# A change to a kernel

A Trainium2 kernel in raw Bass. Each change is traced through the code before it is run; then its result is given, and at the end why.

## The inputs

From the reference program:

~~~python
kernel_name = 'mk_xattn_ffn_d1_seqx_r8_a1cd44'
~~~

The reference program's inputs, by name, type and shape:

~~~text
x: float32 [8, 128, 128]
ctx_2048: float32 [8, 120, 256]
mask_BxS2_if0: int32 [8, 120]
L0_xattn_W_in: float32 [128, 128]
L0_xattn_b_in: float32 [128]
L0_xattn_g_res: float32 [128]
L0_xattn_g_init: float32 [256]
L0_ffn_Wr: float32 [8, 128]
L0_ffn_Wg: float32 [8, 512, 128]
L0_ffn_Wu: float32 [8, 512, 128]
L0_ffn_Wd: float32 [8, 128, 512]
~~~

## The kernel

This version passes the check below. Parts that the changes do not touch are left out, as marked.

~~~python
from contextlib import ExitStack
import numpy as np
import concourse.bass as bass
from concourse import mybir
ALU = mybir.AluOpType
ACT = mybir.ActivationFunctionType
F32 = mybir.dt.float32
F32R = mybir.dt.float32r
BF16 = mybir.dt.bfloat16
I32 = mybir.dt.int32
AX_X = mybir.AxisListType.X
P = 128
B = 8
S = 128
D = 128
CW = 256
PL = 120
E = 8
F = 512
FC = F // P
HALVES = 2
HB = B // HALVES
HT = HB * S
UNITS = HALVES * FC
RING = 4
AHEAD = UNITS
LEAD = 2
HID = 2
LN_EPS = 1e-5
RMS_EPS = 1e-5
F32_EPS = float(np.finfo(np.float32).eps)
LOW = -3.0e38
C_DECAY, C_DESC, C_ALL = 0, D, D + E
def build(nc, x, ctx_in, mask_t, consts, w_in_t, b_in, g_res, g_init, w_router_t, w_experts, out_t):
    with ExitStack() as stack:
        def sb(name, shape, dt=F32):
            return stack.enter_context(nc.sbuf_tensor(name, shape, dt))
        def psum(name):
            return stack.enter_context(nc.psum_tensor(name, [P, 512], F32))
        def sem(name):
            return stack.enter_context(nc.semaphore(name))
        ps_g = [psum(f"ps_g{i}") for i in range(2)]
        ps_u = [psum(f"ps_u{i}") for i in range(2)]
        ps_x = [psum(f"ps_x{i}") for i in range(2)]
        ps_out = [psum(f"ps_out{i}") for i in range(2)]
        x_sb = sb("x_sb", [P, B, D])
        x_t = sb("x_t", [P, B * S])
        ctx_sb = sb("ctx_sb", [PL, B, CW])
        ctx_sq = sb("ctx_sq", [PL, B, CW])
        patch = sb("patch", [PL, B, D])
        ctx_ss = sb("ctx_ss", [PL, B])
        ctx_ms = sb("ctx_ms", [PL, B])
        ctx_rms = sb("ctx_rms", [PL, B])
        con = sb("con", [P, C_ALL])
        ones = sb("ones", [P, P])
        ident = sb("ident", [P, P])
# ... lines 57 to 62 left out
        seq_rows = sb("seq_rows", [B, B, PL], BF16)
        seq_cols = sb("seq_cols", [PL, B, B], BF16)
        expert_rows = sb("expert_rows", [2 * E, E, P])
        row_pick = sb("row_pick", [2 * E, 2, P], F32R)
        w_in_sb = sb("w_in_sb", [P, D])
        w_in_g = sb("w_in_g", [P, D])
        w_in_c = sb("w_in_c", [P, D])
        g_res_sb = sb("g_res_sb", [P, 1])
        b_in_sb = sb("b_in_sb", [1, D])
        g_init_sb = sb("g_init_sb", [P, D])
        w_router = sb("w_router", [P, E])
        half_neg = sb("half_neg", [P, 8])
        mask_i = sb("mask_i", [PL, B], I32)
        mask_f = sb("mask_f", [PL, B])
# ... lines 77 to 79 left out
        bound = sb("bound", [B, S])
        plug = sb("plug", [B, S])
        plug_b = sb("plug_b", [B, S], BF16)
        pick = sb("pick", [PL, B * S])
        mix = sb("mix", [PL, B, S])
        stats = sb("stats", [P, 2, B, 6])
        mv = sb("mv", [P, 2, B, 2])
        var_e = sb("var_e", [P, 2, B])
        rstd = sb("rstd", [P, 2, B])
        x_h = sb("x_h", [P, B, D])
        x1 = sb("x1", [P, B, D])
        xr = sb("xr", [P, B, D])
        xr_t = sb("xr_t", [P, B * S])
        xr_hi = sb("xr_hi", [P, B * S], F32R)
        xr_lo = sb("xr_lo", [P, B * S], F32R)
# ... lines 95 to 101 left out
        both = sb("both", [P, B, E])
# ... lines 103 to 125 left out
        y_sb = sb("y_sb", [P, B * S])
        decay = con[0:PL, C_DECAY:C_DECAY + PL]
# ... lines 128 to 130 left out
        con_in = sem("con_in")
        mask_in = sem("mask_in")
        win_in = sem("win_in")
        router_in = sem("router_in")
        bias_in = sem("bias_in")
        ginit_in = sem("ginit_in")
# ... lines 137 to 140 left out
        pool_step = sem("pool_step")
        ident_ready = sem("ident_ready")
        tri_ready = sem("tri_ready")
        iota_ready = sem("iota_ready")
        seq_ready = sem("seq_ready")
        win_ready = sem("win_ready")
        winc_ps = sem("winc_ps")
        winc_ready = sem("winc_ready")
        ss_ready = sem("ss_ready")
        rms_ready = sem("rms_ready")
        patch_ready = sem("patch_ready")
        maskf_ready = sem("maskf_ready")
# ... lines 153 to 157 left out
        pick_ready = sem("pick_ready")
        mix_ps = sem("mix_ps")
# ... lines 160 to 167 left out
        x1_ready = sem("x1_ready")
# ... lines 169 to 171 left out
        xrhi_ready = sem("xrhi_ready")
        xrlo_ready = sem("xrlo_ready")
# ... lines 174 to 181 left out
        rowpick_ready = sem("rowpick_ready")
# ... lines 183 to 195 left out
        hidlo_done = sem("hidlo_done")
        down_done = sem("down_done")
        out_done = sem("out_done")
        y_ready = sem("y_ready")
        def cols(h):
            return slice(h * HT, (h + 1) * HT)
        def seqs(h):
            return slice(h * HB, (h + 1) * HB)
        def loads(e, s):
            return 8 * (e - s) + 16
        block = stack.enter_context(nc.Block())
        @block.sync
        def _(sp):
            xv = x.rearrange("b s d -> s b d")
            cv = ctx_in.rearrange("b p c -> p b c")
            sp.dma_start(mask_i[:], mask_t).then_inc(mask_in, 16)
            sp.dma_start(x_sb[:, seqs(0), :], xv[:, seqs(0), :]).then_inc(x_in[0], 16)
            sp.dma_start(ctx_sb[:, seqs(0), :], cv[:, seqs(0), :]).then_inc(ctx_half[0], 16)
            sp.dma_start(x_sb[:, seqs(1), :], xv[:, seqs(1), :]).then_inc(x_in[1], 16)
            sp.dma_start(ctx_sb[:, seqs(1), :], cv[:, seqs(1), :]).then_inc(ctx_half[1], 16)
            sp.dma_start(con[:], consts).then_inc(con_in, 16)
            sp.dma_start(w_router[:], w_router_t).then_inc(router_in, 16)
            for s in range(2):
                sp.dma_start(wg_raw[:, s, :], w_experts[s, :, 0:F]).then_inc(wg_loaded[s], 16)
                sp.dma_start(wud_raw[:, s, :], w_experts[s, :, F:3 * F]).then_inc(wud_loaded[s], 16)
            with sp.Fori(0, E // 2 - 1) as i:
                e = i * 2
                for s in range(2):
                    nxt = w_experts[bass.ds(e + s + 2, 1)].rearrange("a p n -> (a p) n")
                    sp.wait_ge(wghi_ready, e + s + 1)
                    sp.wait_ge(wglo_ready, e + s + 1)
                    sp.dma_start(wg_raw[:, s, :], nxt[:, 0:F]).then_inc(wg_loaded[s], 16)
                    sp.wait_ge(wudhi_ready, e + s + 1)
                    sp.wait_ge(wudlo_ready, e + s + 1)
                    sp.dma_start(wud_raw[:, s, :], nxt[:, F:3 * F]).then_inc(wud_loaded[s], 16)
            for h in range(HALVES):
                sp.wait_ge(y_ready, h + 1)
                sp.dma_start(out_t[h], y_sb[:, cols(h)]).then_inc(stored, 16)
            sp.wait_ge(stored, 16 * HALVES)
        @block.gpsimd
        def _(pool):
            steps = [0]
            def chain(ins):
                steps[0] += 1
                ins.then_inc(pool_step, 1)
                pool.wait_ge(pool_step, steps[0])
            nc.gpsimd.memset(half_neg[:], -0.5)
            nc.gpsimd.memset(ones[:], 1.0)
            nc.gpsimd.memset(seq_cols[:], 0.0)
            nc.gpsimd.memset(seq_rows[:], 0.0)
            chain(nc.gpsimd.memset(expert_rows[:], 0.0))
            nc.gpsimd.affine_select(out=tri[:], in_=ones[0:PL, 0:PL], compare_op=ALU.is_ge, fill=0.0, base=0,
                                    pattern=[[1, PL]], channel_multiplier=-1).then_inc(tri_ready, 1)
            nc.gpsimd.affine_select(out=ident[:], in_=ones[:], compare_op=ALU.is_equal, fill=0.0, base=0,
                                    pattern=[[-1, P]], channel_multiplier=1).then_inc(ident_ready, 1)
            nc.gpsimd.iota(t1_i[:], pattern=[[1, S]], base=1, channel_multiplier=0)
            nc.gpsimd.iota(p1_i[:], pattern=[[0, 1]], base=1, channel_multiplier=1).then_inc(iota_ready, 1)
            nc.gpsimd.memset(seq_cols[:].rearrange("p b m -> p (b m)")[:, 0:B * B:B + 1], 1.0)
            nc.gpsimd.affine_select(out=seq_rows[:], in_=seq_rows[:], compare_op=ALU.not_equal, fill=1.0, base=0,
                                    pattern=[[-1, B], [0, PL]], channel_multiplier=1).then_inc(seq_ready, 1)
            pool.wait_ge(ident_ready, 1)
            nc.gpsimd.tensor_scalar(centre[:], ident[:], 1.0, -1.0 / D, ALU.mult, ALU.add)
            pool.wait_ge(win_in, 32)
            nc.gpsimd.tensor_tensor(w_in_g[:], w_in_sb[:], g_res_sb[:].to_broadcast([P, D]), ALU.mult
                                    ).then_inc(win_ready, 1)
            def power(stage, h):
                pool.wait_ge(var_ready, HALVES * stage + h + 1)
                nc.gpsimd.tensor_tensor(rstd[:, stage, seqs(h)], var_e[:, stage, seqs(h)],
                                        half_neg[:, 0:HB], ALU.pow).then_inc(rstd_ready, 1)
            power(0, 0)
            chain(nc.gpsimd.affine_select(out=expert_rows[:], in_=expert_rows[:], compare_op=ALU.not_equal, fill=1.0,
                                          base=0, pattern=[[-1, E], [0, P]], channel_multiplier=1))
            chain(nc.gpsimd.affine_select(out=expert_rows[:], in_=expert_rows[:], compare_op=ALU.not_equal, fill=1.0,
                                          base=-E, pattern=[[-1, E], [0, P]], channel_multiplier=1))
            nc.gpsimd.tensor_copy(row_pick[:, 0, :], expert_rows[:, 0, :]).then_inc(rowpick_ready, 1)
            power(0, 1)
            pool.wait_ge(ginit_in, 16)
            for h in range(HALVES):
                pool.wait_ge(ctx_half[h], 16)
                nc.gpsimd.tensor_tensor(patch[:, seqs(h), :], ctx_sb[:, seqs(h), 0:D],
                                        g_init_sb[0:PL, :].rearrange("p (a d) -> p a d", a=1
                                                                     ).to_broadcast([PL, HB, D]),
                                        ALU.mult).then_inc(patch_ready, 1)
            pool.wait_ge(ss_ready, B)
            chain(nc.gpsimd.tensor_scalar(ctx_ms[:], ctx_ss[:], 1.0 / CW, RMS_EPS, ALU.mult, ALU.add))
            nc.gpsimd.tensor_tensor(ctx_rms[:], ctx_ms[:], half_neg[0:PL, 0:B], ALU.pow).then_inc(rms_ready, 1)
            def low_gate(e, s):
                pool.wait_ge(wghi_ready, e + 1)
                nc.gpsimd.tensor_tensor(wg_lo[:, s, :], wg_raw[:, s, :], wg_hi[:, s, :].bitcast(F32), ALU.subtract
                                        ).then_inc(wglo_ready, 1)
            def low_updown(e, s):
                pool.wait_ge(wudhi_ready, e + 1)
                nc.gpsimd.tensor_tensor(wud_lo[:, s, :], wud_raw[:, s, :], wud_hi[:, s, :].bitcast(F32), ALU.subtract
                                        ).then_inc(wudlo_ready, 1)
            def low_scaled(e, s, h):
                pool.wait_ge(xshi_ready, HALVES * e + h + 1)
                nc.gpsimd.tensor_tensor(xs_lo[:, s, cols(h)], xs[:, s, cols(h)], xs_hi[:, s, cols(h)].bitcast(F32),
                                        ALU.subtract).then_inc(xslo_ready, 1)
            def expert(e, s, last):
                t = 1 - s
                if not (last and s == 1):
                    rows = expert_rows[:, e + 1, :] if isinstance(e, int) else \
                        expert_rows[:, bass.ds(e + 1, 1), :].rearrange("k a p -> k (a p)")
                    if not isinstance(e, int) or e > 0:
                        pool.wait_ge(spread_ps, HALVES * e)
                    nc.gpsimd.tensor_copy(row_pick[:, t, :], rows).then_inc(rowpick_ready, 1)
                    low_updown(e + 1, t)
                    low_scaled(e + 1, t, 0)
                    low_scaled(e + 1, t, 1)
                if not last:
                    low_gate(e + 2, s)
# ... lines 307 to 319 left out
        def _(act):
            act.dma_start(w_in_sb[:], w_in_t).then_inc(win_in, 16)
            act.dma_start(g_res_sb[:], g_res).then_inc(win_in, 16)
            act.dma_start(b_in_sb[:], b_in).then_inc(bias_in, 16)
            act.dma_start(g_init_sb[:], g_init.to_broadcast([P, D])).then_inc(ginit_in, 16)
            def squares(h):
                act.wait_ge(ctx_half[h], 16)
                for b in range(h * HB, (h + 1) * HB):
                    nc.scalar.activation(ctx_sq[:, b, :], ctx_sb[:, b, :], ACT.Square, accum_out=ctx_ss[:, b:b + 1]
                                         ).then_inc(ss_ready, 1)
            def copy_xt(h):
                act.wait_ge(xt_ps, h + 1)
                nc.scalar.activation(x_t[:, cols(h)], ps_x[h][:], ACT.Copy).then_inc(xt_ready, 1)
            copy_xt(0)
            act.wait_ge(winc_ps, 1)
            nc.scalar.activation(w_in_c[:], ps_out[1][:, 0:D], ACT.Copy).then_inc(winc_ready, 1)
            squares(0)
            copy_xt(1)
            squares(1)
            def round_gate(e, s):
                act.wait_ge(wg_loaded[s], loads(e, s))
                nc.scalar.activation(wg_hi[:, s, :], wg_raw[:, s, :], ACT.Copy).then_inc(wghi_ready, 1)
            def round_updown(e, s):
                act.wait_ge(wud_loaded[s], loads(e, s))
                nc.scalar.activation(wud_hi[:, s, :], wud_raw[:, s, :], ACT.Copy).then_inc(wudhi_ready, 1)
            round_gate(0, 0)
            round_gate(1, 1)
            round_updown(0, 0)
            for h in range(HALVES):
                act.wait_ge(xrt_ps, h + 1)
                nc.scalar.activation(xr_t[:, cols(h)], ps_g[h][:], ACT.Copy).then_inc(xrt_ready, 1)
                act.wait_ge(xrt_ready, h + 1)
                nc.scalar.activation(xr_hi[:, cols(h)], xr_t[:, cols(h)], ACT.Copy).then_inc(xrhi_ready, 1)
            def relu(n, g, fresh):
                act.wait_ge(g_done, n + 1)
                if not fresh:
                    act.wait_ge(hid_done, n - AHEAD + 1)
                nc.scalar.activation(relu_g[:, g % AHEAD, :], ps_g[g % 2][:], ACT.Relu).then_inc(relu_done, 1)
            def high(n, g, fresh):
                act.wait_ge(hid_done, n + 1)
                if not fresh:
                    act.wait_ge(down_done, n - RING + 1)
                nc.scalar.activation(hid_hi[:, g % RING, :], hid[:, g % HID, :], ACT.Copy).then_inc(hidhi_done, 1)
            def round_scaled(e, s, h):
                act.wait_ge(xs_ready, HALVES * e + h + 1)
                nc.scalar.activation(xs_hi[:, s, cols(h)], xs[:, s, cols(h)], ACT.Copy).then_inc(xshi_ready, 1)
            relu(0, 0, True)
            act.wait_ge(lgm_ready, 1)
            nc.scalar.activation(ex[:], lgm[:], ACT.Exp).then_inc(ex_ready, 1)
            for n in range(1, 3):
                relu(n, n, True)
            act.wait_ge(top2_ready, 1)
            nc.scalar.activation(ex2[:], top[:, 1, :], ACT.Exp).then_inc(ex2_ready, 1)
            for n in range(3, 7):
                relu(n, n, True)
            act.wait_ge(weight_ps, 1)
            nc.scalar.activation(weight_t[:, cols(0)], ps_x[0][0:2 * E, :], ACT.Copy).then_inc(weightt_ready, 1)
            relu(7, 7, True)
            round_scaled(0, 0, 0)
            round_scaled(0, 0, 1)
            high(0, 0, True)
            def expert(e, s, first, last):
                for u in range(UNITS):
                    k = UNITS * e + u
                    if not (last and s == 1 and u == UNITS - 1):
                        high(k + 1, u + 1, first and s == 0 and u + 1 < RING)
                    if not (last and s == 1):
                        relu(k + AHEAD, u, False)
                        if u == 1:
                            if not (first and s == 0):
                                act.wait_ge(down_done, UNITS * e)
                            round_updown(e + 1, 1 - s)
                        if u in (3, 5):
                            round_scaled(e + 1, 1 - s, (u - 3) // 2)
                    if u == 4 and not last:
                        act.wait_ge(g_done, UNITS * (e + 1))
                        round_gate(e + 2, s)
            for s in range(2):
# ... lines 398 to 404 left out
        def _(dve):
            steps = [0]
            def step(ins):
                steps[0] += 1
                ins.then_inc(dve_step, 1)
                return steps[0]
            def chain(ins):
                dve.wait_ge(dve_step, step(ins))
            def row_stats(src, stage, h):
                for j in range(h * HB, (h + 1) * HB):
                    last = nc.vector.bn_stats(stats[:, stage, j, :], src[:, j, :])
                return step(last)
            def moments(stage, h, stats_at):
                dve.wait_ge(dve_step, stats_at)
                for j in range(h * HB, (h + 1) * HB):
                    last = nc.vector.bn_aggr(mv[:, stage, j, :], stats[:, stage, j, :])
                chain(last)
                scale, shift = (1.0 + RMS_EPS, RMS_EPS * LN_EPS) if stage == 0 else (1.0, LN_EPS)
                nc.vector.tensor_scalar(var_e[:, stage, seqs(h)], mv[:, stage, seqs(h), 1], scale, shift,
                                        ALU.mult, ALU.add).then_inc(var_ready, 1)
            dve.wait_ge(iota_ready, 1)
            nc.vector.tensor_copy(t1[:], t1_i[:])
            step(nc.vector.tensor_copy(p1[:], p1_i[:]))
            dve.wait_ge(mask_in, 16)
            nc.vector.tensor_copy(mask_f[:], mask_i[:]).then_inc(maskf_ready, 1)
            dve.wait_ge(csum_ready, 1)
            chain(nc.vector.tensor_scalar(wrap[:], ps_u[0][0:PL, 0:B], 0.5, float(S), ALU.is_lt, ALU.mult))
            chain(nc.vector.tensor_tensor(bpos[:], ps_u[0][0:PL, 0:B], wrap[:], ALU.add))
            for h in range(HALVES):
                nc.vector.tensor_tensor(hit[:, seqs(h), :],
                                        t1[:].rearrange("p (a t) -> p a t", a=1).to_broadcast([PL, HB, S]),
                                        bpos[:, seqs(h)].rearrange("p (b a) -> p b a", a=1).to_broadcast([PL, HB, S]),
                                        ALU.is_equal).then_inc(hit_ready, 1)
            dve.wait_ge(x_in[0], 16)
            at0 = row_stats(x_sb, 0, 0)
            moments(0, 0, at0)
            dve.wait_ge(count_ready, 1)
            chain(nc.vector.tensor_scalar(bound[:], ps_u[1][0:B, 0:S], 1.0, None, ALU.min))
            chain(nc.vector.tensor_tensor_scan(plug[:], ones[0:B, 0:S], bound[:], 0.0, ALU.mult, ALU.add))
            nc.vector.tensor_scalar(plug_b[:], plug[:], 1.0, float(PL), ALU.max, ALU.min).then_inc(plug_ready, 1)
            dve.wait_ge(x_in[1], 16)
            at1 = row_stats(x_sb, 0, 1)
            for h in range(HALVES):
                dve.wait_ge(plug_bc, h + 1)
                nc.vector.tensor_scalar(pick[:, cols(h)], ps_out[h][0:PL, :], p1[:], None, ALU.is_equal
                                        ).then_inc(pick_ready, 1)
            moments(0, 1, at1)
            def add_projection(h):
                dve.wait_ge(rstd_ready, h + 1)
                dve.wait_ge(proj_ps, h + 1)
                for j in range(HB):
                    b = h * HB + j
                    last = nc.vector.scalar_tensor_tensor(x_h[:, b, :], ps_g[h][:, j * D:(j + 1) * D],
                                                          rstd[:, 0, b:b + 1], x_sb[:, b, :], ALU.mult, ALU.add)
                last.then_inc(xh_ready, 1)
            def scale_mix(h):
                dve.wait_ge(rms_ready, 1)
                dve.wait_ge(mix_ps, h + 1)
                nc.vector.tensor_tensor(mix[:, seqs(h), :], ps_u[h][0:PL, :].rearrange("p (b t) -> p b t", b=HB),
                                        ctx_rms[:, seqs(h)].rearrange("p (b a) -> p b a", a=1
                                                                      ).to_broadcast([PL, HB, S]),
                                        ALU.mult).then_inc(mix_ready, 1)
            def add_depooled(h):
                dve.wait_ge(depool_ps, h + 1)
                dve.wait_ge(xh_ready, h + 1)
                nc.vector.tensor_tensor(x1[:, seqs(h), :], x_h[:, seqs(h), :],
                                        ps_x[h][:].rearrange("p (b d) -> p b d", b=HB), ALU.add
                                        ).then_inc(x1_ready, 1)
                dve.wait_ge(x1_ready, h + 1)
            def normalise(h):
                dve.wait_ge(rstd_ready, HALVES + h + 1)
                for j in range(h * HB, (h + 1) * HB):
                    last = nc.vector.tensor_scalar(xr[:, j, :], x1[:, j, :], mv[:, 1, j, 0:1], rstd[:, 1, j:j + 1],
                                                   ALU.subtract, ALU.mult)
                last.then_inc(xr_ready, 1)
            add_projection(0)
            scale_mix(0)
            scale_mix(1)
            add_projection(1)
            add_depooled(0)
            at0 = row_stats(x1, 1, 0)
            moments(1, 0, at0)
            add_depooled(1)
            at1 = row_stats(x1, 1, 1)
            moments(1, 1, at1)
            normalise(0)
            normalise(1)
            for h in range(HALVES):
                dve.wait_ge(xrhi_ready, h + 1)
                nc.vector.tensor_tensor(xr_lo[:, cols(h)], xr_t[:, cols(h)], xr_hi[:, cols(h)].bitcast(F32),
                                        ALU.subtract).then_inc(xrlo_ready, 1)
            def wide(v):
                return v.rearrange("p (b a) -> p b a", a=1).to_broadcast([P, B, E])
            logits = ps_u[0][:, 0:B * E].rearrange("p (b e) -> p b e", b=B)
            dve.wait_ge(con_in, 16)
            dve.wait_ge(logits_ps, 1)
            chain(nc.vector.reduce_max(top[:, 0, :], logits, AX_X))
            nc.vector.tensor_tensor(lgm[:], logits, wide(top[:, 0, :]), ALU.subtract).then_inc(lgm_ready, 1)
            dve.wait_ge(lgm_ready, 1)
            chain(nc.vector.scalar_tensor_tensor(tie[:, 0], lgm[:], 0.0, desc, ALU.is_equal, ALU.mult))
# ... lines 505 to 531 left out
            nc.vector.tensor_tensor(weight_hl[:, :, E:2 * E], weight[:], weight_hl[:, :, 0:E].bitcast(F32),
                                    ALU.subtract).then_inc(weight_ready, 1)
            dve.wait_ge(weight_ps, 2)
            nc.vector.tensor_copy(weight_t[:, cols(1)], ps_x[1][0:2 * E, :]).then_inc(weightt_ready, 1)
            def scale_tokens(e, s, h, fresh):
                dve.wait_ge(spread_ps, HALVES * e + h + 1)
                if not fresh:
                    dve.wait_ge(u_done, UNITS * (e - 1))
                    dve.wait_ge(xslo_ready, HALVES * (e - 2) + h + 1)
                nc.vector.tensor_tensor(xs[:, s, cols(h)], xr_t[:, cols(h)], ps_x[h][:], ALU.mult
                                        ).then_inc(xs_ready, 1)
            for h in range(HALVES):
                scale_tokens(0, 0, h, True)
            for h in range(HALVES):
                dve.wait_ge(xshi_ready, h + 1)
                nc.vector.tensor_tensor(xs_lo[:, 0, cols(h)], xs[:, 0, cols(h)], xs_hi[:, 0, cols(h)].bitcast(F32),
                                        ALU.subtract).then_inc(xslo_ready, 1)
            def hidden(n, g, fresh):
                dve.wait_ge(relu_done, n + 1)
                dve.wait_ge(u_done, n + 1)
                if not fresh:
                    dve.wait_ge(hidhi_done, n - HID + 1)
                    dve.wait_ge(hidlo_done, n - HID + 1)
                nc.vector.tensor_tensor(hid[:, g % HID, :], relu_g[:, g % AHEAD, :], ps_u[g % 2][:], ALU.mult
                                        ).then_inc(hid_done, 1)
            def low(n, g, fresh):
                dve.wait_ge(hidhi_done, n + 1)
                if not fresh:
                    dve.wait_ge(down_done, n - RING + 1)
                nc.vector.tensor_tensor(hid_lo[:, g % RING, :], hid[:, g % HID, :],
                                        hid_hi[:, g % RING, :].bitcast(F32), ALU.subtract).then_inc(hidlo_done, 1)
            hidden(0, 0, True)
            hidden(1, 1, True)
            low(0, 0, True)
            def expert(e, s, first, last):
                for u in range(UNITS):
                    k = UNITS * e + u
                    end = last and s == 1
                    if not (end and u + 1 >= UNITS):
                        low(k + 1, u + 1, first and s == 0 and u + 1 < RING)
                    if not (end and u + LEAD >= UNITS):
                        hidden(k + LEAD, u + LEAD, False)
                    if u in (2, 4) and not end:
                        scale_tokens(e + 1, 1 - s, (u - 2) // 2, first and s == 0)
            for s in range(2):
                expert(s, s, True, False)
            with dve.Fori(1, E // 2 - 1) as i:
                for s in range(2):
                    expert(i * 2 + s, s, False, False)
            for s in range(2):
                expert(E - 2 + s, s, False, True)
            for h in range(HALVES):
                dve.wait_ge(out_done, h + 1)
                nc.vector.tensor_copy(y_sb[:, cols(h)], ps_out[h][:]).then_inc(y_ready, 1)
        @block.tensor
        def _(pe):
            def transpose_half(src, dst, h, done):
                for j in range(HB):
                    last = nc.tensor.transpose(dst[:, j * S:(j + 1) * S], src[:, h * HB + j, :], ident[:])
                last.then_inc(done, 1)
            pe.wait_ge(tri_ready, 1)
            pe.wait_ge(maskf_ready, 1)
            nc.tensor.matmul(ps_u[0][0:PL, 0:B], tri[:], mask_f[:], start=True, stop=True).then_inc(csum_ready, 1)
            pe.wait_ge(ident_ready, 1)
            pe.wait_ge(x_in[0], 16)
            transpose_half(x_sb, ps_x[0], 0, xt_ps)
            pe.wait_ge(win_ready, 1)
            nc.tensor.matmul(ps_out[1][:, 0:D], centre[:], w_in_g[:], start=True, stop=True).then_inc(winc_ps, 1)
            pe.wait_ge(seq_ready, 1)
            for b in range(B):
# ... lines 602 to 606 left out
            transpose_half(x_sb, ps_x[1], 1, xt_ps)
            def project(h):
                pe.wait_ge(winc_ready, 1)
                pe.wait_ge(xt_ready, h + 1)
                for j in range(HB):
                    b = h * HB + j
                    last = nc.tensor.matmul(ps_g[h][:, j * D:(j + 1) * D], x_t[:, b * S:(b + 1) * S], w_in_c[:],
                                            start=True, stop=True)
                last.then_inc(proj_ps, 1)
            project(0)
            pe.wait_ge(plug_ready, 1)
            for h in range(HALVES):
                for j in range(HB):
                    last = nc.tensor.matmul(ps_out[h][0:PL, j * S:(j + 1) * S], seq_rows[:, h * HB + j, :], plug_b[:],
                                            start=True, stop=True)
                last.then_inc(plug_bc, 1)
            project(1)
            pe.wait_ge(bias_in, 16)
            for h in range(HALVES):
                for j in range(HB):
                    nc.tensor.matmul(ps_x[h][:, j * D:(j + 1) * D], ones[0:1, :], b_in_sb[:], start=(j == 0),
                                     stop=False, skip_group_check=True)
            pe.wait_ge(con_in, 16)
            for h in range(HALVES):
                pe.wait_ge(pick_ready, h + 1)
                nc.tensor.matmul(ps_u[h][0:PL, :], decay, pick[:, cols(h)], start=True, stop=True).then_inc(mix_ps, 1)
            for h in range(HALVES):
                pe.wait_ge(mix_ready, h + 1)
                pe.wait_ge(patch_ready, h + 1)
                for j in range(HB):
                    last = nc.tensor.matmul(ps_x[h][:, j * D:(j + 1) * D], mix[:, h * HB + j, :],
                                            patch[:, h * HB + j, :], start=False, stop=(j == HB - 1),
                                            skip_group_check=True)
                last.then_inc(depool_ps, 1)
            for h in range(HALVES):
                pe.wait_ge(x1_ready, h + 1)
                for j in range(HB):
                    nc.tensor.matmul(ps_out[h][:, j * S:(j + 1) * S], x1[:, h * HB + j, :], ident[:],
                                     start=(j == 0), stop=False, skip_group_check=True)
            for h in range(HALVES):
                pe.wait_ge(xr_ready, h + 1)
                transpose_half(xr, ps_g[h], h, xrt_ps)
# ... lines 649 to 655 left out
            def three(o, w_h, w_l, v_h, v_l, start, stop):
                nc.tensor.matmul(o, w_h, v_h, start=start, stop=False, skip_group_check=True)
                nc.tensor.matmul(o, w_h, v_l, start=False, stop=False, skip_group_check=True)
                return nc.tensor.matmul(o, w_l, v_h, start=False, stop=stop, skip_group_check=True)
            def gate(e, s, u, fresh):
                h, fc = u // FC, u % FC
                if u == 0:
                    pe.wait_ge(wglo_ready, e + 1)
                if not fresh:
                    pe.wait_ge(relu_done, UNITS * e + u - 1)
                c = slice(fc * P, (fc + 1) * P)
                three(ps_g[u % 2][:], wg_hi[:, s, c], wg_lo[:, s, c], xr_hi[:, cols(h)], xr_lo[:, cols(h)],
                      True, True).then_inc(g_done, 1)
            def up(e, s, u, fresh):
                h, fc = u // FC, u % FC
                if u == 0:
                    pe.wait_ge(wudlo_ready, e + 1)
                if u % FC == 0:
                    pe.wait_ge(xslo_ready, HALVES * e + h + 1)
                if not fresh:
                    pe.wait_ge(hid_done, UNITS * e + u - 1)
                c = slice(fc * P, (fc + 1) * P)
                three(ps_u[u % 2][:], wud_hi[:, s, c], wud_lo[:, s, c], xs_hi[:, s, cols(h)], xs_lo[:, s, cols(h)],
                      True, True).then_inc(u_done, 1)
            def down(e, s, u, last):
                h, fc = u // FC, u % FC
                n = UNITS * e + u
                pe.wait_ge(hidhi_done, n + 1)
                pe.wait_ge(hidlo_done, n + 1)
                c = slice(F + fc * D, F + (fc + 1) * D)
                end = last and s == 1 and fc == FC - 1
                ins = three(ps_out[h][:], wud_hi[:, s, c], wud_lo[:, s, c], hid_hi[:, u % RING, :],
                            hid_lo[:, u % RING, :], False, end)
                ins.then_inc(out_done if end else down_done, 1)
            def spread(e, s, h, fresh):
                pe.wait_ge(rowpick_ready, e + 1)
                if not fresh:
                    pe.wait_ge(xs_ready, HALVES * (e - 1) + h + 1)
                nc.tensor.matmul(ps_x[h][:], row_pick[:, s, :], weight_t[:, cols(h)], start=True, stop=True
                                 ).then_inc(spread_ps, 1)
            for u in range(AHEAD):
                if u == 0:
                    pe.wait_ge(xrlo_ready, 1)
                if u == FC:
                    pe.wait_ge(xrlo_ready, 2)
                gate(0, 0, u, u < 2)
                if u == AHEAD - 3:
# ... lines 703 to 708 left out
            for h in range(HALVES):
                pe.wait_ge(weightt_ready, HALVES)
                spread(0, 0, h, True)
            for u in range(LEAD):
                up(0, 0, u, u < 2)
            def expert(e, s, first, last):
                for u in range(UNITS):
                    end = last and s == 1
                    if not end:
                        gate(e + 1, 1 - s, u, False)
                    if u + LEAD < UNITS:
                        up(e, s, u + LEAD, False)
                    elif not end:
                        up(e + 1, 1 - s, u + LEAD - UNITS, False)
                    down(e, s, u, last)
                    if u in (1, 3) and not end:
                        spread(e + 1, 1 - s, (u - 1) // 2, False)
# ... lines 726 to 733 left out
def constants():
    con = np.zeros((P, C_ALL), np.float32)
    i = np.arange(P)
    logp = np.float64(np.float32(-0.001))
    decay = -np.expm1(logp)
    k = i[:, None] - i[None, :]
    con[:, C_DECAY:C_DECAY + P] = np.where(k >= 0, np.exp(logp) * decay ** np.maximum(k, 0), 0.0)
    con[:, C_DESC:C_DESC + E] = E - np.arange(E)
    return con
def kernel(x, ctx_2048, mask_BxS2_if0, L0_xattn_W_in, L0_xattn_b_in, L0_xattn_g_res, L0_xattn_g_init,
# ... lines 744 to 746 left out
    con = constants()
# ... lines 748 to 764 left out
    args = [nc.dram_tensor(k, v.shape, mybir.dt.from_np(v.dtype), kind="ExternalInput").ap()
            for k, v in arrays.items()]
    out_t = nc.dram_tensor("out_t", (HALVES, D, HT), F32, kind="ExternalOutput").ap()
# ... lines 768 to 772 left out
~~~

## The check

Each version is built for the chip and then run in the instruction-level simulator with its race detector on. The run must end, and the outputs must be finite and agree with the reference within bounds. A version can fail by a data race, a semaphore race, a deadlock, NaN or inf, wrong values, a read of memory that it has not written, or a refusal by the build. The simulator fills memory that was never written with NaN and refuses most reads of bytes that still belong to an earlier tile.

## Change 1, to the kernel above

~~~diff
--- before.py
+++ after.py
@@ -47,7 +47,7 @@
         x_t = sb("x_t", [P, B * S])
         ctx_sb = sb("ctx_sb", [PL, B, CW])
         ctx_sq = sb("ctx_sq", [PL, B, CW])
-        patch = sb("patch", [PL, B, D])
+        patch = sb("patch", [PL + 1, B, D])
         ctx_ss = sb("ctx_ss", [PL, B])
         ctx_ms = sb("ctx_ms", [PL, B])
         ctx_rms = sb("ctx_rms", [PL, B])
@@ -68,7 +68,6 @@
         w_in_g = sb("w_in_g", [P, D])
         w_in_c = sb("w_in_c", [P, D])
         g_res_sb = sb("g_res_sb", [P, 1])
-        b_in_sb = sb("b_in_sb", [1, D])
         g_init_sb = sb("g_init_sb", [P, D])
         w_router = sb("w_router", [P, E])
         half_neg = sb("half_neg", [P, 8])
@@ -80,8 +79,10 @@
         bound = sb("bound", [B, S])
         plug = sb("plug", [B, S])
         plug_b = sb("plug_b", [B, S], BF16)
-        pick = sb("pick", [PL, B * S])
-        mix = sb("mix", [PL, B, S])
+        pick = sb("pick", [PL, B * S], F32R)
+        decay_hi = sb("decay_hi", [PL, PL], F32R)
+        decay_lo = sb("decay_lo", [PL, PL], F32R)
+        mix = sb("mix", [P, B, S])
         stats = sb("stats", [P, 2, B, 6])
         mv = sb("mv", [P, 2, B, 2])
         var_e = sb("var_e", [P, 2, B])
@@ -143,6 +144,8 @@
         tri_ready = sem("tri_ready")
         iota_ready = sem("iota_ready")
         seq_ready = sem("seq_ready")
+        zeros_ready = sem("zeros_ready")
+        decay_ready = sem("decay_ready")
         win_ready = sem("win_ready")
         winc_ps = sem("winc_ps")
         winc_ready = sem("winc_ready")
@@ -196,7 +199,7 @@
         hidlo_done = sem("hidlo_done")
         down_done = sem("down_done")
         out_done = sem("out_done")
-        y_ready = sem("y_ready")
+        y_ready = [sem(f"y_ready{i}") for i in range(HALVES)]
         def cols(h):
             return slice(h * HT, (h + 1) * HT)
         def seqs(h):
@@ -210,10 +213,10 @@
             cv = ctx_in.rearrange("b p c -> p b c")
             sp.dma_start(mask_i[:], mask_t).then_inc(mask_in, 16)
             sp.dma_start(x_sb[:, seqs(0), :], xv[:, seqs(0), :]).then_inc(x_in[0], 16)
+            sp.dma_start(con[:], consts).then_inc(con_in, 16)
             sp.dma_start(ctx_sb[:, seqs(0), :], cv[:, seqs(0), :]).then_inc(ctx_half[0], 16)
             sp.dma_start(x_sb[:, seqs(1), :], xv[:, seqs(1), :]).then_inc(x_in[1], 16)
             sp.dma_start(ctx_sb[:, seqs(1), :], cv[:, seqs(1), :]).then_inc(ctx_half[1], 16)
-            sp.dma_start(con[:], consts).then_inc(con_in, 16)
             sp.dma_start(w_router[:], w_router_t).then_inc(router_in, 16)
             for s in range(2):
                 sp.dma_start(wg_raw[:, s, :], w_experts[s, :, 0:F]).then_inc(wg_loaded[s], 16)
@@ -229,7 +232,7 @@
                     sp.wait_ge(wudlo_ready, e + s + 1)
                     sp.dma_start(wud_raw[:, s, :], nxt[:, F:3 * F]).then_inc(wud_loaded[s], 16)
             for h in range(HALVES):
-                sp.wait_ge(y_ready, h + 1)
+                sp.wait_ge(y_ready[h], 1)
                 sp.dma_start(out_t[h], y_sb[:, cols(h)]).then_inc(stored, 16)
             sp.wait_ge(stored, 16 * HALVES)
         @block.gpsimd
@@ -240,19 +243,24 @@
                 ins.then_inc(pool_step, 1)
                 pool.wait_ge(pool_step, steps[0])
             nc.gpsimd.memset(half_neg[:], -0.5)
-            nc.gpsimd.memset(ones[:], 1.0)
-            nc.gpsimd.memset(seq_cols[:], 0.0)
-            nc.gpsimd.memset(seq_rows[:], 0.0)
-            chain(nc.gpsimd.memset(expert_rows[:], 0.0))
+            chain(nc.gpsimd.memset(ones[:], 1.0))
             nc.gpsimd.affine_select(out=tri[:], in_=ones[0:PL, 0:PL], compare_op=ALU.is_ge, fill=0.0, base=0,
                                     pattern=[[1, PL]], channel_multiplier=-1).then_inc(tri_ready, 1)
             nc.gpsimd.affine_select(out=ident[:], in_=ones[:], compare_op=ALU.is_equal, fill=0.0, base=0,
                                     pattern=[[-1, P]], channel_multiplier=1).then_inc(ident_ready, 1)
             nc.gpsimd.iota(t1_i[:], pattern=[[1, S]], base=1, channel_multiplier=0)
             nc.gpsimd.iota(p1_i[:], pattern=[[0, 1]], base=1, channel_multiplier=1).then_inc(iota_ready, 1)
+            pool.wait_ge(zeros_ready, 3)
             nc.gpsimd.memset(seq_cols[:].rearrange("p b m -> p (b m)")[:, 0:B * B:B + 1], 1.0)
             nc.gpsimd.affine_select(out=seq_rows[:], in_=seq_rows[:], compare_op=ALU.not_equal, fill=1.0, base=0,
                                     pattern=[[-1, B], [0, PL]], channel_multiplier=1).then_inc(seq_ready, 1)
+            chain(nc.gpsimd.affine_select(out=expert_rows[:], in_=expert_rows[:], compare_op=ALU.not_equal, fill=1.0,
+                                          base=0, pattern=[[-1, E], [0, P]], channel_multiplier=1))
+            rows_at = steps[0] + 1
+            nc.gpsimd.affine_select(out=expert_rows[:], in_=expert_rows[:], compare_op=ALU.not_equal, fill=1.0,
+                                    base=-E, pattern=[[-1, E], [0, P]], channel_multiplier=1
+                                    ).then_inc(pool_step, 1)
+            steps[0] = rows_at
             pool.wait_ge(ident_ready, 1)
             nc.gpsimd.tensor_scalar(centre[:], ident[:], 1.0, -1.0 / D, ALU.mult, ALU.add)
             pool.wait_ge(win_in, 32)
@@ -262,23 +270,21 @@
                 pool.wait_ge(var_ready, HALVES * stage + h + 1)
                 nc.gpsimd.tensor_tensor(rstd[:, stage, seqs(h)], var_e[:, stage, seqs(h)],
                                         half_neg[:, 0:HB], ALU.pow).then_inc(rstd_ready, 1)
-            power(0, 0)
-            chain(nc.gpsimd.affine_select(out=expert_rows[:], in_=expert_rows[:], compare_op=ALU.not_equal, fill=1.0,
-                                          base=0, pattern=[[-1, E], [0, P]], channel_multiplier=1))
-            chain(nc.gpsimd.affine_select(out=expert_rows[:], in_=expert_rows[:], compare_op=ALU.not_equal, fill=1.0,
-                                          base=-E, pattern=[[-1, E], [0, P]], channel_multiplier=1))
-            nc.gpsimd.tensor_copy(row_pick[:, 0, :], expert_rows[:, 0, :]).then_inc(rowpick_ready, 1)
-            power(0, 1)
-            pool.wait_ge(ginit_in, 16)
-            for h in range(HALVES):
+            def scale_patches(h):
                 pool.wait_ge(ctx_half[h], 16)
-                nc.gpsimd.tensor_tensor(patch[:, seqs(h), :], ctx_sb[:, seqs(h), 0:D],
+                nc.gpsimd.tensor_tensor(patch[0:PL, seqs(h), :], ctx_sb[:, seqs(h), 0:D],
                                         g_init_sb[0:PL, :].rearrange("p (a d) -> p a d", a=1
                                                                      ).to_broadcast([PL, HB, D]),
                                         ALU.mult).then_inc(patch_ready, 1)
+            pool.wait_ge(ginit_in, 16)
+            scale_patches(0)
+            power(0, 0)
+            scale_patches(1)
             pool.wait_ge(ss_ready, B)
             chain(nc.gpsimd.tensor_scalar(ctx_ms[:], ctx_ss[:], 1.0 / CW, RMS_EPS, ALU.mult, ALU.add))
             nc.gpsimd.tensor_tensor(ctx_rms[:], ctx_ms[:], half_neg[0:PL, 0:B], ALU.pow).then_inc(rms_ready, 1)
+            power(0, 1)
+            nc.gpsimd.tensor_copy(row_pick[:, 0, :], expert_rows[:, 0, :]).then_inc(rowpick_ready, 1)
             def low_gate(e, s):
                 pool.wait_ge(wghi_ready, e + 1)
                 nc.gpsimd.tensor_tensor(wg_lo[:, s, :], wg_raw[:, s, :], wg_hi[:, s, :].bitcast(F32), ALU.subtract
@@ -320,8 +326,9 @@
         def _(act):
             act.dma_start(w_in_sb[:], w_in_t).then_inc(win_in, 16)
             act.dma_start(g_res_sb[:], g_res).then_inc(win_in, 16)
-            act.dma_start(b_in_sb[:], b_in).then_inc(bias_in, 16)
             act.dma_start(g_init_sb[:], g_init.to_broadcast([P, D])).then_inc(ginit_in, 16)
+            act.dma_start(patch[PL:PL + 1, :, :],
+                          b_in.rearrange("a (c d) -> a c d", c=1).to_broadcast([1, B, D])).then_inc(bias_in, 16)
             def squares(h):
                 act.wait_ge(ctx_half[h], 16)
                 for b in range(h * HB, (h + 1) * HB):
@@ -330,6 +337,8 @@
             def copy_xt(h):
                 act.wait_ge(xt_ps, h + 1)
                 nc.scalar.activation(x_t[:, cols(h)], ps_x[h][:], ACT.Copy).then_inc(xt_ready, 1)
+            act.wait_ge(con_in, 16)
+            nc.scalar.activation(decay_hi[:], decay, ACT.Copy).then_inc(decay_ready, 1)
             copy_xt(0)
             act.wait_ge(winc_ps, 1)
             nc.scalar.activation(w_in_c[:], ps_out[1][:, 0:D], ACT.Copy).then_inc(winc_ready, 1)
@@ -366,14 +375,14 @@
             relu(0, 0, True)
             act.wait_ge(lgm_ready, 1)
             nc.scalar.activation(ex[:], lgm[:], ACT.Exp).then_inc(ex_ready, 1)
-            for n in range(1, 3):
-                relu(n, n, True)
+            relu(1, 1, True)
             act.wait_ge(top2_ready, 1)
             nc.scalar.activation(ex2[:], top[:, 1, :], ACT.Exp).then_inc(ex2_ready, 1)
-            for n in range(3, 7):
+            for n in range(2, 6):
                 relu(n, n, True)
             act.wait_ge(weight_ps, 1)
             nc.scalar.activation(weight_t[:, cols(0)], ps_x[0][0:2 * E, :], ACT.Copy).then_inc(weightt_ready, 1)
+            relu(6, 6, True)
             relu(7, 7, True)
             round_scaled(0, 0, 0)
             round_scaled(0, 0, 1)
@@ -391,6 +400,9 @@
                             round_updown(e + 1, 1 - s)
                         if u in (3, 5):
                             round_scaled(e + 1, 1 - s, (u - 3) // 2)
+                    if last and s == 1 and u == 5:
+                        act.wait_ge(out_done, 1)
+                        nc.scalar.activation(y_sb[:, cols(0)], ps_out[0][:], ACT.Copy).then_inc(y_ready[0], 1)
                     if u == 4 and not last:
                         act.wait_ge(g_done, UNITS * (e + 1))
                         round_gate(e + 2, s)
@@ -422,11 +434,15 @@
                 scale, shift = (1.0 + RMS_EPS, RMS_EPS * LN_EPS) if stage == 0 else (1.0, LN_EPS)
                 nc.vector.tensor_scalar(var_e[:, stage, seqs(h)], mv[:, stage, seqs(h), 1], scale, shift,
                                         ALU.mult, ALU.add).then_inc(var_ready, 1)
+            nc.vector.memset(seq_cols[:], 0.0).then_inc(zeros_ready, 1)
+            nc.vector.memset(seq_rows[:], 0.0).then_inc(zeros_ready, 1)
+            nc.vector.memset(expert_rows[:], 0.0).then_inc(zeros_ready, 1)
+            chain(nc.vector.memset(mix[96:P, :, :], 1.0))
+            dve.wait_ge(mask_in, 16)
+            nc.vector.tensor_copy(mask_f[:], mask_i[:]).then_inc(maskf_ready, 1)
             dve.wait_ge(iota_ready, 1)
             nc.vector.tensor_copy(t1[:], t1_i[:])
             step(nc.vector.tensor_copy(p1[:], p1_i[:]))
-            dve.wait_ge(mask_in, 16)
-            nc.vector.tensor_copy(mask_f[:], mask_i[:]).then_inc(maskf_ready, 1)
             dve.wait_ge(csum_ready, 1)
             chain(nc.vector.tensor_scalar(wrap[:], ps_u[0][0:PL, 0:B], 0.5, float(S), ALU.is_lt, ALU.mult))
             chain(nc.vector.tensor_tensor(bpos[:], ps_u[0][0:PL, 0:B], wrap[:], ALU.add))
@@ -437,13 +453,16 @@
                                         ALU.is_equal).then_inc(hit_ready, 1)
             dve.wait_ge(x_in[0], 16)
             at0 = row_stats(x_sb, 0, 0)
-            moments(0, 0, at0)
             dve.wait_ge(count_ready, 1)
             chain(nc.vector.tensor_scalar(bound[:], ps_u[1][0:B, 0:S], 1.0, None, ALU.min))
             chain(nc.vector.tensor_tensor_scan(plug[:], ones[0:B, 0:S], bound[:], 0.0, ALU.mult, ALU.add))
             nc.vector.tensor_scalar(plug_b[:], plug[:], 1.0, float(PL), ALU.max, ALU.min).then_inc(plug_ready, 1)
+            moments(0, 0, at0)
             dve.wait_ge(x_in[1], 16)
             at1 = row_stats(x_sb, 0, 1)
+            dve.wait_ge(decay_ready, 1)
+            nc.vector.tensor_tensor(decay_lo[:], decay, decay_hi[:].bitcast(F32), ALU.subtract
+                                    ).then_inc(decay_ready, 1)
             for h in range(HALVES):
                 dve.wait_ge(plug_bc, h + 1)
                 nc.vector.tensor_scalar(pick[:, cols(h)], ps_out[h][0:PL, :], p1[:], None, ALU.is_equal
@@ -460,7 +479,7 @@
             def scale_mix(h):
                 dve.wait_ge(rms_ready, 1)
                 dve.wait_ge(mix_ps, h + 1)
-                nc.vector.tensor_tensor(mix[:, seqs(h), :], ps_u[h][0:PL, :].rearrange("p (b t) -> p b t", b=HB),
+                nc.vector.tensor_tensor(mix[0:PL, seqs(h), :], ps_u[h][0:PL, :].rearrange("p (b t) -> p b t", b=HB),
                                         ctx_rms[:, seqs(h)].rearrange("p (b a) -> p b a", a=1
                                                                       ).to_broadcast([PL, HB, S]),
                                         ALU.mult).then_inc(mix_ready, 1)
@@ -481,18 +500,20 @@
             scale_mix(0)
             scale_mix(1)
             add_projection(1)
+            def low_tokens(h):
+                dve.wait_ge(xrhi_ready, h + 1)
+                nc.vector.tensor_tensor(xr_lo[:, cols(h)], xr_t[:, cols(h)], xr_hi[:, cols(h)].bitcast(F32),
+                                        ALU.subtract).then_inc(xrlo_ready, 1)
             add_depooled(0)
             at0 = row_stats(x1, 1, 0)
             moments(1, 0, at0)
             add_depooled(1)
             at1 = row_stats(x1, 1, 1)
+            normalise(0)
             moments(1, 1, at1)
-            normalise(0)
             normalise(1)
-            for h in range(HALVES):
-                dve.wait_ge(xrhi_ready, h + 1)
-                nc.vector.tensor_tensor(xr_lo[:, cols(h)], xr_t[:, cols(h)], xr_hi[:, cols(h)].bitcast(F32),
-                                        ALU.subtract).then_inc(xrlo_ready, 1)
+            low_tokens(0)
+            low_tokens(1)
             def wide(v):
                 return v.rearrange("p (b a) -> p b a", a=1).to_broadcast([P, B, E])
             logits = ps_u[0][:, 0:B * E].rearrange("p (b e) -> p b e", b=B)
@@ -567,9 +588,11 @@
                 for u in range(UNITS):
                     k = UNITS * e + u
                     end = last and s == 1
+                    if end and u + LEAD < UNITS:
+                        hidden(k + LEAD, u + LEAD, False)
                     if not (end and u + 1 >= UNITS):
                         low(k + 1, u + 1, first and s == 0 and u + 1 < RING)
-                    if not (end and u + LEAD >= UNITS):
+                    if not end:
                         hidden(k + LEAD, u + LEAD, False)
                     if u in (2, 4) and not end:
                         scale_tokens(e + 1, 1 - s, (u - 2) // 2, first and s == 0)
@@ -580,9 +603,8 @@
                     expert(i * 2 + s, s, False, False)
             for s in range(2):
                 expert(E - 2 + s, s, False, True)
-            for h in range(HALVES):
-                dve.wait_ge(out_done, h + 1)
-                nc.vector.tensor_copy(y_sb[:, cols(h)], ps_out[h][:]).then_inc(y_ready, 1)
+            dve.wait_ge(out_done, 2)
+            nc.vector.tensor_copy(y_sb[:, cols(1)], ps_out[1][:]).then_inc(y_ready[1], 1)
         @block.tensor
         def _(pe):
             def transpose_half(src, dst, h, done):
@@ -613,36 +635,28 @@
                     last = nc.tensor.matmul(ps_g[h][:, j * D:(j + 1) * D], x_t[:, b * S:(b + 1) * S], w_in_c[:],
                                             start=True, stop=True)
                 last.then_inc(proj_ps, 1)
-            project(0)
             pe.wait_ge(plug_ready, 1)
             for h in range(HALVES):
                 for j in range(HB):
                     last = nc.tensor.matmul(ps_out[h][0:PL, j * S:(j + 1) * S], seq_rows[:, h * HB + j, :], plug_b[:],
                                             start=True, stop=True)
                 last.then_inc(plug_bc, 1)
+            project(0)
+            pe.wait_ge(decay_ready, 2)
+            for h in range(HALVES):
+                pe.wait_ge(pick_ready, h + 1)
+                nc.tensor.matmul(ps_u[h][0:PL, :], decay_hi[:], pick[:, cols(h)], start=True, stop=False)
+                nc.tensor.matmul(ps_u[h][0:PL, :], decay_lo[:], pick[:, cols(h)], start=False, stop=True
+                                 ).then_inc(mix_ps, 1)
             project(1)
             pe.wait_ge(bias_in, 16)
-            for h in range(HALVES):
-                for j in range(HB):
-                    nc.tensor.matmul(ps_x[h][:, j * D:(j + 1) * D], ones[0:1, :], b_in_sb[:], start=(j == 0),
-                                     stop=False, skip_group_check=True)
-            pe.wait_ge(con_in, 16)
-            for h in range(HALVES):
-                pe.wait_ge(pick_ready, h + 1)
-                nc.tensor.matmul(ps_u[h][0:PL, :], decay, pick[:, cols(h)], start=True, stop=True).then_inc(mix_ps, 1)
             for h in range(HALVES):
                 pe.wait_ge(mix_ready, h + 1)
                 pe.wait_ge(patch_ready, h + 1)
                 for j in range(HB):
-                    last = nc.tensor.matmul(ps_x[h][:, j * D:(j + 1) * D], mix[:, h * HB + j, :],
-                                            patch[:, h * HB + j, :], start=False, stop=(j == HB - 1),
-                                            skip_group_check=True)
+                    last = nc.tensor.matmul(ps_x[h][:, j * D:(j + 1) * D], mix[0:PL + 1, h * HB + j, :],
+                                            patch[:, h * HB + j, :], start=True, stop=True)
                 last.then_inc(depool_ps, 1)
-            for h in range(HALVES):
-                pe.wait_ge(x1_ready, h + 1)
-                for j in range(HB):
-                    nc.tensor.matmul(ps_out[h][:, j * S:(j + 1) * S], x1[:, h * HB + j, :], ident[:],
-                                     start=(j == 0), stop=False, skip_group_check=True)
             for h in range(HALVES):
                 pe.wait_ge(xr_ready, h + 1)
                 transpose_half(xr, ps_g[h], h, xrt_ps)
@@ -709,6 +723,11 @@
             for h in range(HALVES):
                 pe.wait_ge(weightt_ready, HALVES)
                 spread(0, 0, h, True)
+            for h in range(HALVES):
+                pe.wait_ge(x1_ready, h + 1)
+                for j in range(HB):
+                    nc.tensor.matmul(ps_out[h][:, j * S:(j + 1) * S], x1[:, h * HB + j, :], ident[:],
+                                     start=(j == 0), stop=False, skip_group_check=True)
             for u in range(LEAD):
                 up(0, 0, u, u < 2)
             def expert(e, s, first, last):
~~~

### Trace

1. The diff, in order.
 - `patch` grows to 121 partitions and `b_in_sb` goes. `pick` becomes F32R, `decay_hi` and `decay_lo` are new, and `mix` gets 128 partitions.
 - Semaphores `zeros_ready` and `decay_ready` are added, and `y_ready` becomes a list of two.
 - SP: `consts` loads earlier, and stores wait `y_ready[h]`.
 - Pool: three memsets leave, `expert_rows` selects move up, and patches and powers are reordered.
 - ACT: the bias goes by DMA into `patch[120]`. `decay_hi` is added first, `ex2` and the `weight_t` copy are issued earlier among the relus, and the last expert copies `y_sb` half 0.
 - DVE: memsets added, mask before iota, `moments(0, 0)` after `plug_ready`, `decay_lo` added, `normalise(0)` before `moments(1, 1)`, and `hidden` before `low` in the last expert.
 - PE: `project(0)` moves after the plug broadcast. The mix matmuls are split hi/lo and moved before `project(1)`. Bias matmuls are removed, depool has K=121, and the x1 identity matmuls move after the first spreads.

2. Bias row. `chain(nc.vector.memset(mix[96:P, :, :], 1.0))` fills partitions 96 to 127, and `scale_mix` later overwrites 0 to 119, so row 120 stays 1. The chain orders the two writes. `patch[PL:PL + 1]` is written by a DMA that raises `bias_in` to 16, while Pool writes only rows 0 to 119. PE waits `bias_in`, `mix_ready` and `patch_ready`. Each depool output is one matmul with `start=True` on its own 128 columns. As the Trainium skill states for `first_mm`, this clears bits but not data, so the four neighbours in a bank survive. This closes.

3. Decay split. ACT waits `con_in`, writes `decay_hi` and raises `decay_ready` to 1. DVE waits 1, writes `decay_lo` and raises it to 2. DVE's own increment follows its wait, so only ACT can meet value 1; PE waits 2. `pick` holds 0 or 1, exact in F32R, and both matmuls have F32R operands of 120 by 120 and 120 by 512. The `ps_u` readers (`wrap`, `bpos`, `bound`) are chained on DVE before `pick_ready`, so the bank writes are ordered. This closes.

4. Zero memsets on DVE. Three increments of `zeros_ready` precede Pool's wait for 3, and Pool only then writes `seq_cols`, `seq_rows` and `expert_rows`. Pool step counts run: ones 1, first select 2 with wait, second select 3 without wait, `ctx_ms` 4 with wait. The `row_pick` copy comes after that wait for 4, which includes the second select. `ones` is chained before `iota_ready`, which DVE waits before its scan. This closes.

5. Moving `project(0)`. Which waits leave with it? Its body begins `pe.wait_ge(winc_ready, 1)` and `pe.wait_ge(xt_ready, h + 1)`. Before the change it stood ahead of the plug broadcast, so PE had passed `winc_ready` before writing `ps_out`. Now PE issues the `winc_ps` matmul into `ps_out[1][:, 0:D]`, the count matmuls, the second transposes, then `pe.wait_ge(plug_ready, 1)` and the broadcast. For h=1, j=0 the broadcast writes `ps_out[1][0:120, 0:128]`. ACT reads the same bytes with `nc.scalar.activation(w_in_c[:], ps_out[1][:, 0:D], ACT.Copy)` and signals `winc_ready` only then.

6. Does `plug_ready` imply that read by another path? DVE reaches `plug_ready` through `iota_ready`, `mask_in`, `csum_ready`, `x_in[0]` and `count_ready`. These come from Pool, DMAs and PE; none comes from ACT. DVE's first wait on ACT is `decay_ready`, which follows `plug_ready` in its stream and in any case precedes ACT's `w_in_c` copy. Of the other engines' semaphores, Pool's work before `iota_ready` and `seq_ready` waits only `zeros_ready`. The transposes into `ps_x[1]` wait on nothing printed from ACT. Lines 602 to 606, inside the count loop and up to the second transposes, are left out; they are unchanged, and no printed line there waits for `winc_ready`.

7. Can the two really meet? ACT must first wait `con_in`, write `decay_hi`, run the 512-column `copy_xt(0)`, then wait `winc_ps`. PE and DVE go on meanwhile with counts, `bound`, `plug` and `plug_b`. A late `con_in` holds ACT but none of that path. So the ACT read and the PE write of bank `ps_out[1]` have no semaphore edge between them. The Trainium skill says any two engines on one bank and quadrant at once is a collision, and here even the columns coincide. The surviving `winc_ready` wait in `project(0)` comes after the broadcast, too late. This is a finding.

8. Remaining DVE and Pool order. `moments(0, 0)` after the plug only delays `power(0, 0)`. `power(0, 1)` waits `var_ready` 2, which does not depend on `rms_ready`. `normalise(0)` needs `rstd_ready` 3, from `var_ready` 3 given by `moments(1, 0)`, already issued. The Pool lines issuing the stage 1 powers fall in the left-out part, so their order is not asserted.

9. Relu order on ACT. `gate(0, 0, 5)` needs `relu_done` 4. ACT issues relus 2 to 5 before its `weight_ps` wait, so PE reaches its u=5 point without needing relu 6. PE's lines 703 to 708 are left out. The printed order gives no cycle.

10. Last expert, k=56 to 63. At u=0 `hidden(58)` waits `hidhi_done` 57 and `hidlo_done` 57; `low(56)` came in the previous expert's last trip. At u=3 `hidden(61)` needs 60, given by `low(59)` at u=2. At u=5 `hidden(63)` needs 62, given by `low(61)` at u=4. The `hid` slot of n is that of n-2, read by then. At u=6 `low(63)` needs `down_done` 60: unit 59 counts on `out_done`, so unit 60 supplies that value, and it depends on nothing later. No cycle.

11. Output. ACT at u=5 waits `out_done` 1, given by unit 59, and reads `ps_out[0]` while PE, of the two `ps_out` banks, writes only `ps_out[1]`. DVE waits 2 for half 1. Separate `y_ready` semaphores keep the two producers apart. The x1 seed still precedes the first `down` on PE, and its `x1_ready` waits come after all `pick` reads of `ps_out`. These close.

12. Forecast: one fault stands, the unordered ACT read and PE write of `ps_out[1]`. It arises early, before any output, and a race detector that goes by semaphore order sees it on any schedule. Wrong `w_in_c` values would be only a consequence. A data race, a PSUM bank conflict, is expected first.

Verdict before the run: it fails with a data race (chance of passing: 5 in 100).

### Result

The version failed with a data race.

~~~text
PsumBankConflict: PSUM bank conflict (core 0): PE WRITE(ps_out1) and the earlier Activation READ(ps_out1) both use PSUM bank 7, partitions 0-31, and nothing orders them: the earlier instruction is Activation instruction #7 and engine PE is only synchronized with Activation instructions through #0.
Prior Instruction I-261 : ACT Activation wait:S[winc_ps]>=1 out=[dt.float32@w_in_c_set:[[128, 128], [1, 128]]] in=[dt.float32@ps_out1_set:[[512, 128], [1, 128]], 0, 1, 0] func=ActivationFunctionType.Copy  update:S[winc_ready]++1
Current Instruction I-1441 :  PE Matmult out=[dt.float32@ps_out1_set:[[512, 120], [1, 128]]] in=[dt.bfloat16@plug_b_set:[[128, 8], [1, 128]], dt.bfloat16@seq_rows_set+480:[[960, 8], [1, 120]]] start_tensor_calc=True stop_tensor_calc=True tile_size=(32, 128) tile_position=(0, 0) 
~~~

## Trying a fix

Steps 5 to 7 found this: I-261, ACT's `w_in_c` read of `ps_out[1]`, meets I-1441, PE's plug broadcast at partitions 0-31 of bank 7. PE needs `winc_ready` before the broadcast; a wait there leaves `project(0)` in its new place.

~~~diff
--- before.py
+++ after.py
@@ -637,4 +637,5 @@
                 last.then_inc(proj_ps, 1)
             pe.wait_ge(plug_ready, 1)
+            pe.wait_ge(winc_ready, 1)
             for h in range(HALVES):
                 for j in range(HB):
~~~

ACT raises `winc_ready` on the very read that collided, so every broadcast write now follows it. ACT's read needs `con_in`, `xt_ps` and `winc_ps`; PE issues its two increments before the new wait, so no cycle arises. The second wait inside `project` stays harmless. The remaining risk is a fault that this one hid, in the depool, the moved seeds or the left-out lines; the printed waits show none. Chance of passing: 87 in 100.

The patched version passed the check.

The run confirms the cause, and the added wait cures the fault: the read now precedes the broadcast for the detector; the patched version was not run on a chip. One wait adds a little more order than needed, since the `h` = 0 broadcast writes only `ps_out[0]`, another bank, and need not wait for that read. By the printed code a wait placed before the `h` = 1 matmuls alone would also mend it; that was not run. `project(0)` keeps its new place.

## Why change 1 failed

The rule is on the Trainium skill's page for PSUM: two engines may not access one bank and quadrant at the same time, so a semaphore has to order them. Before the change the first line of `project(0)`, ahead of the broadcast, protected these lines.

A chip would be open to harm. By that page, overlapping accesses raise `PSUM_COLLISION` and can spoil the read. The bytes coincide too, so a broadcast that lands wholly before the read would make ACT copy the wrong values into `w_in_c`, with no overlap in time. Whether the timing lets either happen was not run.

The trace in hindsight. The forecast of the trace was right. Steps 5 and 6 decided it: the wait that left with `project(0)`, then the check that no ACT increment lies behind `plug_ready`. Step 7 then names the bank and columns of the conflict.

Step 6 rested partly on left-out lines 602 to 606; steps 8 and 9 stopped short of theirs. The message settles the doubt of step 6, since it finds nothing that orders PE's broadcast write after that ACT read. The patched version leaves the lines of steps 2, 3, 4, 9, 10 and 11 unaltered, and the check met no fault there.

To carry over. When a matmul group is moved ahead of another, list the waits inside the group that is passed over, and check whether one of them was also ordering the moved-up group after another engine's access to the same bytes, or to the same PSUM bank and quadrant. If no other wait gives that order, the moved-up group needs one of its own.
